# A change to a kernel

A Trainium2 kernel in raw Bass. Each change is traced through the code before it is run; then its result is given, and at the end why.

## The inputs

From the reference program:

~~~python
kernel_name = 'mk_xattn_seq_d2_seqx_r8_81db83'
~~~

The reference program's inputs, by name, type and shape:

~~~text
x: float32 [64, 64, 256]
ctx_2048: float32 [64, 64, 256]
mask_1x1xSxS2_fc1: float32 [1, 1, 64, 64]
mask_Bx1xSxS2_ff1: float32 [64, 1, 64, 64]
L0_xattn_ln1_s: float32 [256]
L0_xattn_ln1_b: float32 [256]
L0_xattn_w_qkv: float32 [256, 768]
L0_xattn_b_qkv: float32 [768]
L0_xattn_w_ao: float32 [256, 256]
L0_xattn_b_ao: float32 [256]
L0_xattn_ln2_s: float32 [256]
L0_xattn_ln2_b: float32 [256]
L0_xattn_w_q: float32 [256, 256]
L0_xattn_b_q: float32 [256]
L0_xattn_w_kv: float32 [256, 512]
L0_xattn_b_kv: float32 [512]
L0_xattn_w_co: float32 [256, 256]
L0_xattn_b_co: float32 [256]
L0_xattn_ln3_s: float32 [256]
L0_xattn_ln3_b: float32 [256]
L0_xattn_w1: float32 [256, 1024]
L0_xattn_b1: float32 [1024]
L0_xattn_w2: float32 [1024, 256]
L0_xattn_b2: float32 [256]
L1_xattn_ln1_w: float32 [256]
L1_xattn_ln1_b: float32 [256]
L1_xattn_ln2_w: float32 [256]
L1_xattn_ln2_b: float32 [256]
L1_xattn_maa_x: float32 [256]
L1_xattn_maa_w1: float32 [256, 160]
L1_xattn_maa_w2: float32 [5, 32, 256]
L1_xattn_maa_stack: float32 [1, 5, 256]
L1_xattn_time_decay: float32 [256]
L1_xattn_td_w1: float32 [256, 64]
L1_xattn_td_w2: float32 [64, 256]
L1_xattn_u: float32 [32, 8, 1]
L1_xattn_Wr: float32 [256, 256]
L1_xattn_Wk: float32 [256, 256]
L1_xattn_Wv: float32 [256, 256]
L1_xattn_Wg: float32 [256, 256]
L1_xattn_Wo: float32 [256, 256]
L1_xattn_gn_w: float32 [256]
L1_xattn_gn_b: float32 [256]
L1_xattn_ffn_maa_k: float32 [256]
L1_xattn_ffn_maa_r: float32 [256]
L1_xattn_Wfk: float32 [256, 256]
L1_xattn_Wfr: float32 [256, 256]
L1_xattn_Wfv: float32 [256, 256]
~~~

## The kernel

This version passes the check below. Parts that the changes do not touch are left out, as marked.

~~~python
import concourse.bass as bass
from concourse import mybir
from contextlib import ExitStack
import numpy as np
FP32 = mybir.dt.float32
ALU = mybir.AluOpType
ACT = mybir.ActivationFunctionType
AX = mybir.AxisListType
B, S, C = 64, 64, 256
P = 128
HALVES = C // P
TILES = B * S // P
# ... lines 13 to 18 left out
RH, RS = 32, 8
HPH = RH // HALVES
DM, DD, NMIX = 32, 64, 5
# ... lines 22 to 32 left out
def later(n):
    return not isinstance(n, int) or n > 0
class Core:
    pass
def semaphores(nc, ctx, *names):
    return [ctx.enter_context(nc.semaphore(n)) for n in names]
def col(core, name, i):
    return core.cols[:, COLS[name][0] + i:COLS[name][0] + i + 1]
# ... lines 41 to 43 left out
    whole = {name: (core.weights[name][:, :], dram[name]) for name in (*FIRST_WEIGHTS, *SECOND_WEIGHTS)}
    bias_rows = [(core.rows[:, n, :], dram["rows"][n:n + 1, :].partition_broadcast(P)) for n in range(3)]
    core.loads = {
        "tables": [(core.cols[:, :], dram["cols"]), (core.ident[:, :], dram["ident"]),
                   (core.parity[:, :, :], dram["parity"]), (core.self_mask[:, :], dram["self_mask"])],
        "qkv": [whole["w_qkv"]],
        "self": [*bias_rows, whole["w_ao"]],
        "cross": [(core.cross_mask[:, :], dram["cross_mask"]), whole["w_q"], whole["w_kv"], whole["w_co"]],
# ... lines 52 to 59 left out
    core.load_counts = {phase: 16 * len(group) for phase, group in core.loads.items()}
def attention(core, ctx):
# ... lines 62 to 76 left out
    def sb(name, shape):
        return ctx.enter_context(nc.sbuf_tensor(f"att_{name}", shape, FP32))
# ... lines 79 to 94 left out
    proj = core.banks[0]
# ... lines 96 to 112 left out
    def there(k, t):
        return not isinstance(t, int) or 0 <= k * TILES + t < ALL
# ... lines 115 to 204 left out
        pool.nop(nofuse=True)
# ... lines 206 to 566 left out
        for k, kind in enumerate(("self", "cross")):
# ... lines 568 to 576 left out
    parts = Core()
# ... lines 578 to 583 stand in the diff
CH = 2
RT = CH * P
RB = RT // S
RUNS = B * S // RT
JG = 2
# ... lines 589 to 602 stand in the diff
def late_phase(core, out):
    nc = core.nc
    w = core.w
    with ExitStack() as ctx:
        def sb(name, shape):
            return ctx.enter_context(nc.sbuf_tensor(f"late_{name}", shape, FP32))
# ... lines 609 to 619 left out
        sx = sb("sx", [P, HALVES, RB, S])
        xin = sb("xin", [P, HALVES, RT])
# ... lines 622 to 639 stand in the diff
        centred = core.shared[:, 13840:14352]
# ... lines 641 to 650 stand in the diff
        ch_relu = core.shared[:, 11280:11792]
# ... lines 652 to 660 left out
        def is_last(r):
# ... lines 662 to 685 stand in the diff
                    "norm_ready").split()
# ... lines 687 to 692 stand in the diff
        def norm_of(r):
            return [2 * r < stop for _, stop in NORMS].index(True) + 1
        def s_is(s, value):
            return isinstance(s, int) and s == value
        def there(r):
            return not isinstance(r, int) or 0 <= r < RUNS
# ... lines 699 to 708 left out
        def early(s):
            return isinstance(s, int) and s >= RUNS - 3
        def early_run(s, i):
            return CH * (s - (RUNS - 3)) + i
# ... lines 713 to 715 left out
# ... lines 716 to 721 stand in the diff
            sp.wait_ge(stored, 16 * RUNS)
        @block.gpsimd
        def _(pool):
# ... lines 725 to 738 left out
            def make_bonus(r, u):
                pool.wait_ge(copied, r * 3 + NR)
                if later(r):
                    pool.wait_ge(bonus_sum_ready, r)
                nc.gpsimd.tensor_tensor(bonus[:, :, :], rT[:, u, :, :],
                                        kT[:, u, :, :, :].rearrange("p h b t -> p h (b t)"),
# ... lines 745 to 754 stand in the diff
                pool.wait_ge(scanned, r * GROUPS_R + n + 1)
                half, _ = group(n)
                states = st[:, n, :, :, :].rearrange("p j b t -> p j (b t)")
                nc.gpsimd.tensor_tensor(states, states, rT[:, u, half, :].unsqueeze(1).to_broadcast([P, JG, RT]),
                                        ALU.mult).then_inc(pool_read_ready, 1)
# ... lines 760 to 809 left out
        def _(pe):
            attend, transpose_probs, transpose_heads, attention_out = att.tensor(pe)
            def mlp_transpose(g):
                pe.wait_ge(gxn_ready, g + 1)
                if later(g):
                    pe.wait_ge(mlp_x, g)
                for half in range(HALVES):
                    for c in range(CH):
                        a = half * RT + c * P
                        last = nc.tensor.transpose(mlp[:, a:a + P], gxn[:, c, half * P:(half + 1) * P], core.ident[:, :])
                last.then_inc(gxnT_ready, 1)
# ... lines 821 to 834 left out
            def down(g, part):
                c, lower = divmod(part, 2)
                if part == 0:
                    pe.wait_ge(gelu_ready, (g + 1) * HIDDEN)
                for h in range(lower * HIDDEN // 2, (lower + 1) * HIDDEN // 2):
                    last = nc.tensor.matmul(mlp[:, c * C:(c + 1) * C], hT[:, h, c * P:(c + 1) * P], w["w2"][:, h, :],
                                            start=(h == 0), stop=(h == HIDDEN - 1))
                if part == 3:
                    last.then_inc(down_ready, 1)
            def transpose(r):
                pe.wait_ge(xn_ready, r + 1)
                if later(r):
                    pe.wait_ge(decay_expd, r)
                for half in range(HALVES):
                    for c in range(CH):
                        a = half * RT + c * P
                        last = nc.tensor.transpose(small[:, a:a + P], xn[:, c, half * P:(half + 1) * P], core.ident[:, :])
                last.then_inc(xnT_ready, 1)
# ... lines 853 to 862 left out
            def mix_pair(r, m):
# ... lines 864 to 873 left out
                for half in range(HALVES):
                    for k, bank in ((m, even), (m + 1, odd)):
                        rows = slice(MIX[k] * DM, (MIX[k] + 1) * DM)
# ... lines 877 to 881 left out
            def mix_last(r):
                pe.wait_ge(mixed_ready, r * NMIX + NMIX - 2)
                for half in range(HALVES):
                    for c in range(CH):
                        a = half * RT + c * P
                        last = nc.tensor.matmul(even[:, a:a + P], core.maa_w2b[:, c, half * P:(half + 1) * P],
                                                mixer_b[:, :], start=True, stop=True)
                last.then_inc(mix_ready, 1)
            def project(r, m):
                pe.wait_ge(xm_ready, r * NMIX + m + 1)
                if m == NW:
                    pe.wait_ge(gelu_ready, runs_by(r + 3) * HIDDEN)
# ... lines 894 to 919 stand in the diff
                if later(r - 1):
                    pe.wait_ge(centred_ready, r - 1)
# ... lines 922 to 927 left out
            def bonus_sums(r):
# ... lines 929 to 954 stand in the diff
                    pe.wait_ge(pool_read_ready, (r + 1) * PER_SUM)
                else:
                    pe.wait_ge(read_ready, r * (GROUPS_R - PER_SUM) + (q + 1 - int(q > POOL_SUM)) * PER_SUM)
                if q == 0 and later(r):
                    pe.wait_ge(o_copied, r)
                for jl in range(JQ):
                    rows = slice(jl * RH, (jl + 1) * RH)
                    states = st[:, q * PER_SUM + jl // JG, jl % JG, :, :].rearrange("p b t -> p (b t)")
# ... lines 963 to 965 left out
            def transpose_o(r):
# ... lines 967 to 975 left out
                last.then_inc(oT_ready, 1)
            def transpose_on(r):
# ... lines 978 to 984 stand in the diff
                        last = nc.tensor.transpose(even[:, a:a + P], (on_last if is_last(r) else on)[:, c * C + half * P:c * C + (half + 1) * P],
                                                   core.ident[:, :])
                last.then_inc(onT_ready, 1)
            def project_out(r):
                pe.wait_ge(y_ready, r + 1)
                for c in range(CH):
                    for kb in range(HALVES):
                        a = kb * RT + c * P
                        last = nc.tensor.matmul(odd[:, c * C:(c + 1) * C], yT[:, a:a + P], w["WoT"][:, kb, :],
                                                start=(kb == 0), stop=(kb == HALVES - 1))
# ... lines 995 to 1069 stand in the diff
                    pe.wait_ge(mlp_x, RUNS)
                elif r == EARLY:
                    pe.wait_ge(gate_done, RUNS)
                elif r < EARLY and r % 2 == 0:
# ... lines 1074 to 1079 stand in the diff
                    pe.wait_ge(ch_xc_ready, r)
# ... lines 1081 to 1086 left out
            def ch_keys(r, u):
# ... lines 1088 to 1098 left out
                        last = nc.tensor.matmul(ch_bank("key", r)[:, half * RT:(half + 1) * RT],
                                                w["WfkT"][:, kb, half * P:(half + 1) * P], ch_xk[:, u, kb, :],
                                                start=(kb == 0), stop=(kb == HALVES - 1))
                last.then_inc(ch_key_ready, 1)
            def ch_receptances(r, u):
# ... lines 1104 to 1110 stand in the diff
                    for kb in range(HALVES):
                        last = nc.tensor.matmul(ch_bank("recept", r)[:, c * C:(c + 1) * C], ch_xr[:, u, kb, c * P:(c + 1) * P],
                                                w["WfrT"][:, kb, :], start=(kb == 0), stop=(kb == HALVES - 1))
                last.then_inc(ch_recept_ready, 1)
            def ch_values(r, u):
# ... lines 1116 to 1125 left out
                        last = nc.tensor.matmul(ch_bank("value", r)[:, c * C:(c + 1) * C], ch_kk[:, u, a:a + P],
                                                w["WfvT"][:, kb, :], start=(kb == 0), stop=(kb == HALVES - 1))
# ... lines 1128 to 1183 left out
        def _(act):
# ... lines 1185 to 1233 left out
            def mixer(r):
                act.wait_ge(mixer_ready, r + 1)
                nc.scalar.activation(mixer_a[:, :], small[:, 0:RT], ACT.Tanh)
                for c in range(CH):
                    rows = slice(c * DD, c * DD + DM)
                    last = nc.scalar.activation(mixer_b[rows, :], small[rows, RT:RT + P], ACT.Tanh)
                last.then_inc(mixer_tanh, 1)
            def copy(r, u, m):
                act.wait_ge(proj_ready, r * NMIX + m + 1)
                if m == NW:
                    nc.scalar.activation(decay_in[:, :], proj[:, 0:P], ACT.Tanh).then_inc(decay_tanh, 1)
# ... lines 1245 to 1271 stand in the diff
                    last = nc.scalar.activation(decay_exp[:, half * RB:(half + 1) * RB, :].rearrange("p b t -> p (b t)"),
                                                small[:, half * RT:(half + 1) * RT], ACT.Exp,
                                                bias=col(core, "time_decay", half))
                last.then_inc(decay_expd, 1)
# ... lines 1276 to 1283 left out
            def set_states(r, q):
                half, j0 = q % HALVES, q // HALVES * JQ
                if later(r):
                    act.wait_ge(summed, r * SUMS + q + 1 - SUMS)
                nc.scalar.activation(
                    st[:, q * PER_SUM:(q + 1) * PER_SUM, :, :, 0].rearrange("p n j b -> p (n j) b"),
                    core.state0[:, half * RS + j0:half * RS + j0 + JQ, ds(r, RB)], ACT.Copy).then_inc(first_states, 1)
            def square(r):
# ... lines 1292 to 1294 left out
                else:
                    src, dst = centred, squares
                    if later(r):
                        act.wait_ge(var_ready, r)
# ... lines 1299 to 1308 stand in the diff
                if there(s + 2):
                    act.wait_ge(moments_ready, s + 3)
                if there(s - 1):
                    act.wait_ge(var_ready, s)
# ... lines 1313 to 1366 left out
            def ch_tanh(r, u):
                act.wait_ge(ch_recept_ready, r + 1)
                if later(r - 1):
                    act.wait_ge(ch_out_ready, r - 1)
                nc.scalar.activation(ch_rr[:, u, :], ch_bank("recept", r), ACT.Tanh, scale=0.5).then_inc(ch_rr_ready, 1)
# ... lines 1372 to 1381 left out
            def body(s, u):
                if there(s):
                    copy(s, u, NG)
# ... lines 1385 to 1407 stand in the diff
                    for q in range(UPS):
# ... lines 1409 to 1424 left out
                if there(s + 1):
# ... lines 1426 to 1444 stand in the diff
                    invert_deviations(s)
# ... lines 1446 to 1451 left out
                if s_is(s, RUNS - 1):
# ... lines 1453 to 1466 stand in the diff
            def s_inverts(s):
# ... lines 1468 to 1487 left out
            square(RUNS - 2)
# ... lines 1489 to 1495 stand in the diff
            ch_square(EARLY + 1, 1)
# ... lines 1497 to 1522 left out
        def _(dve):
            def prepare():
                dve.wait_ge(core.loaded["recurrent"], core.load_counts["recurrent"])
# ... lines 1526 to 1533 stand in the diff
            def mlp_residual(g):
# ... lines 1535 to 1571 left out
            def gate(r, u):
                dve.wait_ge(gate_ready, r + 1)
                if later(r - 1):
# ... lines 1575 to 1597 stand in the diff
            def read(r, u, n):
                if n // PER_SUM == POOL_SUM:
                    return
                half, j0 = group(n)
                dve.wait_ge(scanned, r * GROUPS_R + n + 1)
# ... lines 1603 to 1627 stand in the diff
                dve.wait_ge(mean_ready, r + 1)
                if later(r) and not is_last(r):
                    dve.wait_ge(on_ready, r)
# ... lines 1631 to 1636 left out
            def sum_squares(r):
# ... lines 1638 to 1640 left out
                nc.vector.tensor_reduce(out=(var_last if is_last(r) else moments[:, 2 * CH:]).rearrange("p (c h) -> p c h", c=CH),
                                        in_=(squares_last if is_last(r) else squares)[:, :].rearrange("p (c j h) -> p c h j", c=CH, j=RS),
                                        op=ALU.add, axis=AX.X).then_inc(var_ready, 1)
            def apply_gate(r, u):
# ... lines 1645 to 1651 stand in the diff
                xs = core.x[:, ds(r, CH * C)]
                nc.vector.tensor_tensor(xs, odd, xs, ALU.add).then_inc(x_ready, 1)
# ... lines 1654 to 1696 left out
                nc.vector.scalar_tensor_tensor(out=ch_rr[:, u, :], in0=ch_rr[:, u, :], scalar=1.0, in1=ch_bank("value", r),
                                               op0=ALU.add, op1=ALU.mult).then_inc(ch_rv_ready, 1)
# ... lines 1699 to 1705 left out
                    ch_mix(s + 2, u)
# ... lines 1707 to 1714 stand in the diff
# ... lines 1715 to 1727 left out
                    if n == 1 and early(s):
# ... lines 1729 to 1734 stand in the diff
                        if there(s + 2) and not s_is(s, -2):
# ... lines 1736 to 1772 left out
            variances(att.first_mlp)
# ... lines 1774 to 1779 stand in the diff
# ... lines 1780 to 1806 left out
def build(nc, dram, out):
    core = Core()
    core.nc, core.dram = nc, dram
    with ExitStack() as ctx:
        def sb(name, shape, scope=ctx):
            return scope.enter_context(nc.sbuf_tensor(name, shape, FP32))
# ... lines 1813 to 1816 left out
        core.weights, core.w = {}, {}
        core.x = sb("x", [P, TILES * C])
        core.cols = sb("cols", [P, NCOLS])
        core.ident = sb("ident", [P, P])
        core.stats = sb("stats", [P, TILES * 6])
        core.norm_tmp = sb("norm_tmp", [P, 3, TILES])
        core.neg_mean = sb("neg_mean", [P, TILES])
        core.rstd = sb("rstd", [P, TILES])
        core.eps = sb("eps", [P, 1])
        core.psum = ctx.enter_context(nc.psum_tensor("psum", [P, 8 * 512], FP32))
        core.banks = [core.psum[:, i * 512:(i + 1) * 512] for i in range(8)]
        core.head_sum = sb("head_sum", [P, HALVES, P])
        core.maa_w2a, core.maa_w2b = sb("maa_w2a", [P, C]), sb("maa_w2b", [P, CH, C])
        core.td_w2 = sb("td_w2", [P, CH, C])
        core.state_rows = sb("state_rows", [P, 2, HALVES, B])
        core.state0 = sb("state0", [P, HALVES * RS, B])
        core.rows = sb("rows", [P, 3, C])
        weights({k: FIRST_WEIGHTS[k] for k in ("w1", "w2")}, ctx)
        weights(SECOND_WEIGHTS, ctx)
# ... lines 1836 to 1841 stand in the diff
        core.q_bias = sb("q_bias", [P, 2, HALVES])
        core.self_mask = sb("self_mask", [P, S])
        core.self_bias = sb("self_bias", [P, S])
        core.values = core.shared[:, 16912:18000].rearrange("p (u b r d) -> p u b r d", u=4, b=BPT, r=PAIRS)
# ... lines 1846 to 1850 left out
def lay_out(inputs):
# ... lines 1852 to 1857 left out
    def rows(w):
# ... lines 1859 to 1869 left out
    ctx = a["ctx_2048"]
# ... lines 1871 to 1908 left out
~~~

## The check

Each version is built for the chip and then run in the instruction-level simulator with its race detector on. The run must end, and the outputs must be finite and agree with the reference within bounds. A version can fail by a data race, a semaphore race, a deadlock, NaN or inf, wrong values, a read of memory that it has not written, or a refusal by the build. The simulator fills memory that was never written with NaN and refuses most reads of bytes that still belong to an earlier tile. The race detector takes semaphore waits and drains, with what follows from them, as order. Queue order serves between TensorE's matmuls and transposes, except in the row-tile case below; on another engine it does not order a compute instruction's write after an earlier compute instruction's read, whatever the distance. It also counts as data races, when nothing orders them, two engines on one PSUM bank and 32-partition quadrant, reads included; two matmuls from different row tiles of one tiling mode into one bank and quadrant; and two Pool instructions in which different Q7 cores both read or both write the same 16 partitions, the cores being counted from each operand's start partition. A wait on an engine's compute instruction covers its earlier compute instructions. Most reads of SBUF or PSUM bytes last written under another tensor's name are refused, padding included.

## Change 1, to the kernel above

~~~diff
--- before.py
+++ after.py
@@ -578,6 +578,7 @@
     parts.sync, parts.gpsimd, parts.tensor, parts.scalar, parts.vector = (
         sync_part, gpsimd_part, tensor_part, scalar_part, vector_part)
     parts.x_ready, parts.norm_ready, parts.first_mlp, parts.all = x_ready, norm_ready, FIRST_MLP, ALL
+    parts.bias_added = bias_added
     return parts
 MIX = (1, 2, 0, 3, 4)
 NW, NV, NK, NR, NG = range(NMIX)
@@ -589,14 +590,12 @@
 GROUPS_R = HALVES * RS // JG
 JQ = P // RH
 PER_SUM = JQ // JG
-PAIRS_J = RS // JG
-LAST_USE = [max(n for n in range(GROUPS_R) if n // PER_SUM // HALVES * JQ + n % PER_SUM * JG == JG * pair)
-            for pair in range(PAIRS_J)]
 POOL_SUM = 1
 SUMS = GROUPS_R * JG // JQ
 HIDDEN = F1 // P
 UPS = HIDDEN // 2
 EARLY = 6
+XM = 3
 def group(n):
     q, part = divmod(n, PER_SUM)
     return q % HALVES, q // HALVES * JQ + part * JG
@@ -622,18 +621,19 @@
         mixer_a = sb("mixer_a", [P, RT])
         mixer_b = sb("mixer_b", [P, P])
         mixed = sb("mixed", [P, 2, HALVES, RT])
-        xm = sb("xm", [P, 2, HALVES, RT])
+        xm = [*(sb(f"xm{i}", [P, HALVES, RT])[:, :, :] for i in range(2)),
+              core.shared[:, 13328:13840].rearrange("p (h t) -> p h t", h=HALVES)]
         decay_in = sb("decay_in", [P, P])
         decay_exp = sb("decay_exp", [P, HALVES * RB, S])
         gate_tanh = sb("gate_tanh", [P, HALVES * RT])
         gates = core.shared[:, 15888:16912].rearrange("p (a b) -> p a b", b=512)
         kT = core.shared[:, 18448:19472].rearrange("p (a b c d) -> p a b c d", b=2, c=4, d=64)
         rT = sb("rT", [P, 2, HALVES, RT])
-        v = core.shared[:, 16912:17936].rearrange("p (a b c) -> p a b c", b=2, c=256)
-        v_rep = core.shared[:, 4096:8192].rearrange("p (a b c) -> p a b c", b=8, c=256)
+        vT = core.shared[:, 16912:17936].rearrange("p (a b c) -> p a b c", b=2, c=256)
+        v_rep = core.shared[:, 4096:8192].rearrange("p (q j t) -> p q j t", q=SUMS, j=JQ)
         wT = sb("wT", [P, 2, HALVES, JG, RB, S])
         bonus = core.shared[:, 17936:18448].rearrange("p (a b) -> p a b", b=256)
-        u_sum = sb("u_sum", [P, HALVES, RH])
+        u_sum = core.rows[:, 0, :].rearrange("p (h n) -> p h n", h=HALVES)
         bonus_v = core.shared[:, 11792:12816].rearrange("p (a b) -> p a b", b=512)
         st = core.shared[:, 0:4096].rearrange("p (a b c d) -> p a b c d", b=2, c=4, d=64)
         o = core.shared[:, 15376:15888]
@@ -641,10 +641,9 @@
         squares = core.shared[:, 14352:14864]
         mean = sb("mean", [P, CH * RH])
         on = core.shared[:, 12816:13328]
-        onT = core.shared[:, 13328:13840]
         yT = core.shared[:, 14864:15376]
         small, even, odd, proj, o_bank, mlp = (core.banks[i] for i in (3, 4, 5, 2, 0, 1))
-        v_banks = core.banks[6:8]
+        k_bank, r_bank = core.banks[6:8]
         ch_xn = core.shared[:, 8192:9216].rearrange("p (a b c) -> p a b c", b=2, c=256)
         ch_xc = core.shared[:, 9216:10256].rearrange("p (a b c d) -> p a b c d", b=2, c=4, d=65)
         ch_sx = core.shared[:, 10256:11280].rearrange("p (a b c d) -> p a b c d", b=2, c=4, d=64)
@@ -662,24 +661,24 @@
             return isinstance(r, int) and r == RUNS - 1
         def ch_bank(stage, r):
             if stage == "tr" and r in (EARLY, EARLY + 1):
-                return (proj, v_banks[1])[r - EARLY]
+                return (proj, k_bank)[r - EARLY]
             if stage == "tr":
                 return mlp
-            return mlp if r < EARLY else {"key": proj, "recept": v_banks[0], "value": v_banks[1]}[stage]
+            return mlp if r < EARLY else {"key": proj, "recept": r_bank, "value": k_bank}[stage]
         names = ("gxn_ready gxnT_ready gln_ready up_ready gelu_ready down_ready mlp_bias mlp_x run_stats_ready moments_ready "
                  "logged rstd_ready shift_ready "
                  "xn_ready xnT_ready xa_ready u_ready sx_ready xin_ready mixer_ready mixer_tanh mix_ready mixed_ready "
                  "xm_ready decay_ready decay_tanh proj_ready copied gate_ready gate_done decay_expd w_ready "
-                 "bonus_ready bonus_sum_ready bonus_v_ready v_ready vj_ready kv_ready scanned read_ready pool_read_ready summed "
-                 "first_states o_copied oT_ready o_ready mean_ready centred_ready sq_ready var_ready on_ready onT_ready "
+                 "bonus_ready bonus_sum_ready bonus_v_ready v_written kv_ready scanned read_ready pool_read_ready summed "
+                 "first_states o_copied oT_ready mean_ready centred_ready sq_ready var_ready on_ready onT_ready "
                  "onT_copied y_ready out_ready x_ready moments_cleared mixer_cleared").split()
         sem = dict(zip(names, semaphores(nc, ctx, *(f"late_{n}" for n in names))))
         (gxn_ready, gxnT_ready, gln_ready, up_ready, gelu_ready, down_ready, mlp_bias, mlp_x, run_stats_ready, moments_ready,
          logged, rstd_ready, shift_ready,
          xn_ready, xnT_ready, xa_ready, u_ready, sx_ready, xin_ready, mixer_ready, mixer_tanh, mix_ready, mixed_ready,
          xm_ready, decay_ready, decay_tanh, proj_ready, copied, gate_ready, gate_done, decay_expd, w_ready,
-         bonus_ready, bonus_sum_ready, bonus_v_ready, v_ready, vj_ready, kv_ready, scanned, read_ready, pool_read_ready, summed,
-         first_states, o_copied, oT_ready, o_ready, mean_ready, centred_ready, sq_ready, var_ready, on_ready, onT_ready,
+         bonus_ready, bonus_sum_ready, bonus_v_ready, v_written, kv_ready, scanned, read_ready, pool_read_ready, summed,
+         first_states, o_copied, oT_ready, mean_ready, centred_ready, sq_ready, var_ready, on_ready, onT_ready,
          onT_copied, y_ready, out_ready, x_ready, moments_cleared, mixer_cleared) = (sem[n] for n in names)
         ch_names = ("xn_ready xnT_ready xc_ready sx_ready mixed_ready key_ready relu_ready kk_ready recept_ready rr_ready "
                     "value_ready rv_ready out_ready stored stats_ready norm_step norm_var norm_logged norm_rstd "
@@ -687,6 +686,7 @@
         (ch_xn_ready, ch_xnT_ready, ch_xc_ready, ch_sx_ready, ch_mixed_ready, ch_key_ready, ch_relu_ready, ch_kk_ready,
          ch_recept_ready, ch_rr_ready, ch_value_ready, ch_rv_ready, ch_out_ready, stored, stats_ready, norm_step, norm_var,
          norm_logged, norm_rstd, norm_ready) = semaphores(nc, ctx, *(f"ch_{n}" for n in ch_names))
+        v_loaded = semaphores(nc, ctx, *(f"late_v_part{q}_loaded" for q in range(SUMS)))
         NORMS = ((0, (RUNS - 6) * CH), ((RUNS - 6) * CH, (RUNS - 3) * CH), ((RUNS - 3) * CH, RUNS * CH))
         att = attention(core, ctx)
         block = ctx.enter_context(nc.Block())
@@ -716,6 +716,32 @@
         @block.sync
         def _(sp):
             att.sync(sp)
+            def spread_values(r, u):
+                sp.wait_ge(copied, r * 3 + NV)
+                sp.nop(nofuse=True)
+                if later(r):
+                    for q in range(SUMS):
+                        sp.wait_ge(v_loaded[q], 16 * r)
+                        sp.nop(nofuse=True)
+                for jl in range(JQ):
+                    sp.dma_start(core.v_rows[:, :, jl, :].rearrange("q h t -> h q t"),
+                                 vT[jl * RH:(jl + 1) * RH, u, :, :]).then_inc(v_written, 16)
+                sp.wait_ge(v_written, 16 * JQ * r + 16 * JQ)
+                sp.nop(nofuse=True)
+                for q in range(SUMS):
+                    half, jq = q % HALVES, q // HALVES
+                    if later(r):
+                        sp.wait_ge(kv_ready, (r - 1) * GROUPS_R + (q + 1) * PER_SUM)
+                        sp.nop(nofuse=True)
+                    sp.dma_start(v_rep[:, q, :, :].rearrange("p j t -> p (j t)"),
+                                 core.v_rows[jq, half * HPH:(half + 1) * HPH, :, :].rearrange("h j t -> h (j t)")
+                                 .unsqueeze(1).to_broadcast([HPH, RS, JQ * RT])).then_inc(v_loaded[q], 16)
+            sp.wait_ge(att.x_ready, att.all)
+            spread_values(0, 0)
+            spread_values(1, 1)
+            with sp.Fori(1, RUNS // 2) as i:
+                spread_values(2 * i, 0)
+                spread_values(2 * i + 1, 1)
             with sp.Fori(0, RUNS) as s:
                 sp.wait_ge(ch_out_ready, s + 1)
                 sp.dma_start(out[:, ds(s, CH * C)], core.x[:, ds(s, CH * C)]).then_inc(stored, 16)
@@ -745,10 +771,10 @@
                                         ALU.mult).then_inc(bonus_ready, 1)
             def mix(r, m):
                 pool.wait_ge(mixed_ready, r * NMIX + m + 1)
-                if m >= 2:
-                    pool.wait_ge(proj_ready, r * NMIX + m - 1)
+                if m >= XM:
+                    pool.wait_ge(proj_ready, r * NMIX + m - XM + 1)
                 nc.gpsimd.tensor_tensor(
-                    xm[:, m % 2, :, :].rearrange("p h (b t) -> p (h b) t", t=S),
+                    xm[m % XM].rearrange("p h (b t) -> p (h b) t", t=S),
                     mixed[:, m % 2, :, :].rearrange("p h (b t) -> p (h b) t", t=S),
                     xa[:, :, :, 1:S + 1].rearrange("p h b t -> p (h b) t"), ALU.add).then_inc(xm_ready, 1)
             def read(r, u, n):
@@ -894,26 +920,26 @@
                     for kb in range(HALVES):
                         for c in range(CH):
                             last = nc.tensor.matmul(proj[c * DD:(c + 1) * DD, 0:P], w["td_w1"][:, kb, :],
-                                                    xm[:, m % 2, kb, c * P:(c + 1) * P],
+                                                    xm[m % XM][:, kb, c * P:(c + 1) * P],
                                                     start=(kb == 0), stop=(kb == HALVES - 1))
                     last.then_inc(proj_ready, 1)
                     return
                 if m == NV:
                     pe.wait_ge(decay_tanh, r + 1)
-                else:
-                    pe.wait_ge(copied, r * 3 + m - 1)
-                if m == NV:
-                    for c in range(CH):
-                        for kb in range(HALVES):
-                            last = nc.tensor.matmul(proj[:, c * C:(c + 1) * C], xm[:, m % 2, kb, c * P:(c + 1) * P],
-                                                    w["WvT"][:, kb, :], start=(kb == 0), stop=(kb == HALVES - 1))
-                    last.then_inc(proj_ready, 1)
-                    return
-                name = {NK: "WkT", NR: "WrT", NG: "WgT"}[m]
+                elif m == NG:
+                    pe.wait_ge(copied, r * 3 + NV)
+                elif later(r):
+                    pe.wait_ge(copied, (r - 1) * 3 + m)
+                    if m == NK:
+                        pe.wait_ge(kv_ready, r * GROUPS_R)
+                    else:
+                        pe.wait_ge(read_ready, r * (GROUPS_R - PER_SUM))
+                name = {NV: "WvT", NK: "WkT", NR: "WrT", NG: "WgT"}[m]
+                bank = {NV: proj, NK: k_bank, NR: r_bank, NG: proj}[m]
                 for half in range(HALVES):
                     for kb in range(HALVES):
-                        last = nc.tensor.matmul(proj[:, half * RT:(half + 1) * RT], w[name][:, kb, half * P:(half + 1) * P],
-                                                xm[:, m % 2, kb, :], start=(kb == 0), stop=(kb == HALVES - 1))
+                        last = nc.tensor.matmul(bank[:, half * RT:(half + 1) * RT], w[name][:, kb, half * P:(half + 1) * P],
+                                                xm[m % XM][:, kb, :], start=(kb == 0), stop=(kb == HALVES - 1))
                 last.then_inc(proj_ready, 1)
             def decay(r):
                 pe.wait_ge(decay_tanh, r + 1)
@@ -929,26 +955,13 @@
                 pe.wait_ge(bonus_ready, r + 1)
                 pe.wait_ge(u_ready, 1)
                 if later(r - 1):
-                    pe.wait_ge(onT_copied, r - 1)
+                    pe.wait_ge(y_ready, r - 1)
                 else:
                     pe.wait_ge(mixed_ready, (r + 1) * NMIX)
-                for c in range(CH):
-                    for half in range(HALVES):
-                        last = nc.tensor.matmul(even[:, c * RH:(c + 1) * RH], bonus[:, half, c * P:(c + 1) * P],
-                                                u_sum[:, half, :], start=(half == 0), stop=(half == HALVES - 1))
+                for half in range(HALVES):
+                    last = nc.tensor.matmul(even[:, 0:RT], u_sum[:, half, :], bonus[:, half, :],
+                                            start=(half == 0), stop=(half == HALVES - 1))
                 last.then_inc(bonus_sum_ready, 1)
-            def spread(r, u, n):
-                half, j0 = group(n)
-                if half == 0:
-                    pe.wait_ge(v_ready, r * PAIRS_J + j0 // JG + 1)
-                if later(r) or n >= 2:
-                    pe.wait_ge(kv_ready, r * GROUPS_R + n - 1)
-                for jj in range(JG):
-                    for c in range(CH):
-                        a = jj * RT + c * P
-                        last = nc.tensor.transpose(v_banks[n % 2][:, a:a + P],
-                                                   v_rep[:, c, j0 + jj, half * P:(half + 1) * P], core.ident[:, :])
-                last.then_inc(vj_ready, 1)
             def sum_heads(r, q):
                 half, jq = q % HALVES, q // HALVES
                 if q == POOL_SUM:
@@ -978,7 +991,7 @@
                 pe.wait_ge(on_ready, r + 1)
                 pe.wait_ge(mixed_ready, runs_by(r + 3) * NMIX)
                 if is_last(r):
-                    pe.wait_ge(onT_copied, r)
+                    pe.wait_ge(y_ready, r)
                 for half in range(HALVES):
                     for c in range(CH):
                         a = half * RT + c * P
@@ -995,75 +1008,73 @@
                 last.then_inc(out_ready, 1)
             def body(s, u):
                 old, now, mixing, norm, mlp_run = there(s - 1), there(s), there(s + 1), there(s + 2), there(s + 3)
-                for n in range(GROUPS_R):
-                    if now:
-                        spread(s, u, n)
-                    if n == 0:
-                        if there(s - 2):
-                            transpose_on(s - 2)
-                        if now:
-                            project(s, NG)
-                        if early(s - 1):
-                            ch_values(early_run(s - 1, 1), 1)
-                    if n == 1:
-                        if now:
-                            bonus_sums(s)
-                        if there(s - 2):
-                            project_out(s - 2)
-                        if mlp_run:
-                            mlp_transpose(s + 3)
-                        if mixing:
-                            mixer(s + 1)
-                        if early(s):
-                            ch_transpose(early_run(s, 0), 0)
-                        if old:
-                            sum_heads(s - 1, 2)
-                            sum_heads(s - 1, 3)
-                    if n == 2:
-                        if mlp_run:
-                            up(s + 3, 0)
-                            up(s + 3, 1)
-                        if mixing:
-                            mix_pair(s + 1, 0)
-                        if early(s):
-                            ch_transpose(early_run(s, 1), 1)
-                    if n == 3:
-                        if old:
-                            transpose_o(s - 1)
-                        if mlp_run:
-                            up(s + 3, 2)
-                            up(s + 3, 3)
-                    if n == 4 and early(s):
-                        ch_keys(early_run(s, 0), 0)
-                    if n == 4 and mixing:
-                        mix_pair(s + 1, 2)
-                        project(s + 1, NW)
-                    if n == 4 and now:
-                        sum_heads(s, 0)
-                        sum_heads(s, 1)
-                    if n == 4 and early(s):
-                        ch_receptances(early_run(s, 0), 0)
-                    if n == 5 and mixing:
-                        project(s + 1, NV)
-                        mix_last(s + 1)
-                    if n == 5 and early(s):
-                        ch_values(early_run(s, 0), 0)
-                    if n == 6:
-                        if mixing:
-                            decay(s + 1)
-                            project(s + 1, NK)
-                        if s_is(s, RUNS - 1):
-                            ch_transpose(EARLY, 0)
-                        if early(s):
-                            ch_keys(early_run(s, 1), 1)
-                    if n == 7 and mixing:
-                        project(s + 1, NR)
-                    if n == 7 and early(s):
-                        ch_receptances(early_run(s, 1), 1)
-                    if n >= 4 and mlp_run:
-                        down(s + 3, n - 4)
-                    if n == 7 and norm:
-                        transpose(s + 2)
+                if there(s - 2):
+                    transpose_on(s - 2)
+                if now:
+                    project(s, NR)
+                    project(s, NG)
+                if early(s - 1):
+                    ch_values(early_run(s - 1, 1), 1)
+                if mlp_run:
+                    mlp_transpose(s + 3)
+                if mixing:
+                    mixer(s + 1)
+                if early(s):
+                    ch_transpose(early_run(s, 0), 0)
+                if now:
+                    bonus_sums(s)
+                if there(s - 2):
+                    project_out(s - 2)
+                if old:
+                    sum_heads(s - 1, 2)
+                    sum_heads(s - 1, 3)
+                if mlp_run:
+                    up(s + 3, 0)
+                    up(s + 3, 1)
+                if mixing:
+                    mix_pair(s + 1, 0)
+                if early(s):
+                    ch_transpose(early_run(s, 1), 1)
+                if old:
+                    transpose_o(s - 1)
+                if mlp_run:
+                    up(s + 3, 2)
+                    up(s + 3, 3)
+                if early(s):
+                    ch_keys(early_run(s, 0), 0)
+                if mixing:
+                    mix_pair(s + 1, 2)
+                    project(s + 1, NW)
+                if now:
+                    sum_heads(s, 0)
+                    sum_heads(s, 1)
+                if early(s):
+                    ch_receptances(early_run(s, 0), 0)
+                if mixing:
+                    project(s + 1, NV)
+                    decay(s + 1)
+                if mlp_run:
+                    down(s + 3, 0)
+                if mixing:
+                    mix_last(s + 1)
+                if early(s):
+                    ch_values(early_run(s, 0), 0)
+                if mlp_run:
+                    down(s + 3, 1)
+                if s_is(s, RUNS - 1):
+                    ch_transpose(EARLY, 0)
+                if early(s):
+                    ch_keys(early_run(s, 1), 1)
+                if mlp_run:
+                    down(s + 3, 2)
+                if norm:
+                    transpose(s + 2)
+                if early(s):
+                    ch_receptances(early_run(s, 1), 1)
+                if mlp_run:
+                    down(s + 3, 3)
+                if mixing:
+                    project(s + 1, NK)
             def ch_transpose(r, u):
                 pe.wait_ge(ch_xn_ready, r + 1)
                 if r == 0:
@@ -1074,6 +1085,7 @@
                     pe.wait_ge(ch_rv_ready, r)
                 elif r == EARLY + 1:
                     pe.wait_ge(kv_ready, RUNS * GROUPS_R)
+                    pe.wait_ge(copied, RUNS * 3)
                 elif r == EARLY + 2:
                     pe.wait_ge(ch_rv_ready, EARLY)
                 else:
@@ -1104,7 +1116,8 @@
                 if r < EARLY:
                     pe.wait_ge(ch_relu_ready, r + 1)
                 elif r == EARLY:
-                    pe.wait_ge(kv_ready, RUNS * GROUPS_R - 1)
+                    pe.wait_ge(read_ready, RUNS * (GROUPS_R - PER_SUM))
+                    pe.wait_ge(copied, RUNS * 3)
                 else:
                     pe.wait_ge(ch_rr_ready, r)
                 for c in range(CH):
@@ -1245,27 +1258,15 @@
                 elif m == NG:
                     nc.scalar.activation(gate_tanh[:, :], proj, ACT.Tanh, scale=0.5).then_inc(gate_ready, 1)
                 elif m == NK:
-                    nc.scalar.activation(kT[:, u, :, :, :].rearrange("p h b t -> p (h b t)"), proj,
+                    nc.scalar.activation(kT[:, u, :, :, :].rearrange("p h b t -> p (h b t)"), k_bank,
                                          ACT.Copy).then_inc(copied, 1)
                 elif m == NR:
-                    nc.scalar.activation(rT[:, u, :, :].rearrange("p h t -> p (h t)"), proj, ACT.Copy).then_inc(copied, 1)
+                    nc.scalar.activation(rT[:, u, :, :].rearrange("p h t -> p (h t)"), r_bank, ACT.Copy).then_inc(copied, 1)
                 else:
-                    nc.scalar.activation(v[:, u, :, :].rearrange("p c n -> p (c n)"), proj, ACT.Copy).then_inc(copied, 1)
-            def repeat_values(r, u, pair):
-                act.wait_ge(copied, r * 3 + NV)
-                if later(r):
-                    act.wait_ge(vj_ready, (r - 1) * GROUPS_R + LAST_USE[pair] + 1)
-                for jj in range(JG):
-                    j = pair * JG + jj
-                    last = nc.scalar.activation(v_rep[:, :, j, :].rearrange("p c (h i) -> p c h i", i=RS),
-                                                v[:, u, :, j * RH:(j + 1) * RH].unsqueeze(3).to_broadcast([P, CH, RH, RS]),
-                                                ACT.Copy)
-                last.then_inc(v_ready, 1)
-            def copy_o(r):
-                act.wait_ge(summed, (r + 1) * SUMS)
-                if later(r):
-                    act.wait_ge(oT_ready, r)
-                nc.scalar.activation(o[:, :], o_bank, ACT.Copy).then_inc(o_copied, 1)
+                    if later(r - 1):
+                        act.wait_ge(bonus_v_ready, r - 1)
+                        act.wait_ge(v_written, 16 * JQ * (r - 1))
+                    nc.scalar.activation(vT[:, u, :, :].rearrange("p c n -> p (c n)"), proj, ACT.Copy).then_inc(copied, 1)
             def decay(r):
                 act.wait_ge(decay_ready, r + 1)
                 for half in range(HALVES):
@@ -1299,10 +1300,8 @@
                 nc.scalar.activation(dst[:, :], src[:, :], ACT.Square, scale=RS ** -0.5).then_inc(sq_ready, 1)
             def copy_on(r):
                 act.wait_ge(onT_ready, r + 1)
-                if later(r):
-                    act.wait_ge(y_ready, r)
-                for half in range(HALVES):
-                    last = nc.scalar.activation(onT[:, half * RT:(half + 1) * RT], even[:, half * RT:(half + 1) * RT],
+                for half in range(HALVES):
+                    last = nc.scalar.activation(even[:, half * RT:(half + 1) * RT], even[:, half * RT:(half + 1) * RT],
                                                 ACT.Identity, scale=col(core, "gn_w", half), bias=col(core, "gn_b", half))
                 last.then_inc(onT_copied, 1)
             def invert_deviations(s):
@@ -1385,23 +1384,15 @@
                 if s_is(s, RUNS - 3):
                     ch_normalise(0, 0)
                     ch_normalise(1, 1)
-                if there(s) and not early(s):
-                    repeat_values(s, u, 2)
-                    repeat_values(s, u, 3)
                 if there(s + 3):
                     mlp_copy_in(s + 3)
                 if there(s + 1):
                     mixer(s + 1)
                 if early(s):
                     ch_copy_in(early_run(s, 0), 0)
-                if there(s - 1):
-                    copy_o(s - 1)
-                    if there(s):
-                        set_states(s, 2)
-                        set_states(s, 3)
-                if early(s):
-                    repeat_values(s, u, 2)
-                    repeat_values(s, u, 3)
+                if there(s - 1) and there(s):
+                    set_states(s, 2)
+                    set_states(s, 3)
                 if there(s + 4):
                     mlp_normalise(s + 4)
                 if there(s + 3):
@@ -1426,19 +1417,15 @@
                     if later(s + 1):
                         set_states(s + 1, 0)
                     copy(s + 1, 1 - u, NV)
-                    repeat_values(s + 1, 1 - u, 0)
                     if later(s + 1):
                         set_states(s + 1, 1)
                 if not s_is(s, RUNS - 1):
                     nc.scalar.preload_act_table_set("natural_log_exp_and_others")
                 if there(s + 1):
                     decay(s + 1)
-                    copy(s + 1, 1 - u, NK)
                     make_decays(s + 1, 1 - u)
                 if early(s) and s < RUNS - 1:
                     ch_square(early_run(s, 1), 1)
-                if there(s + 1):
-                    repeat_values(s + 1, 1 - u, 1)
                 if s_is(s, -2):
                     invert_attention(att.first_mlp)
                 if s_inverts(s):
@@ -1453,14 +1440,16 @@
                     ch_copy_in(EARLY, 0)
                     ch_normalise(EARLY + 1, 1)
                     ch_square(EARLY - 1, 1)
+                if early(s):
+                    ch_tanh(early_run(s, 1), 1)
+                if there(s + 2):
+                    copy_in(s + 2)
+                if there(s + 1):
+                    copy(s + 1, 1 - u, NK)
+                if there(s - 1) and not s_is(s, RUNS - 1):
+                    copy_on(s - 1)
                 if there(s + 1):
                     copy(s + 1, 1 - u, NR)
-                if early(s):
-                    ch_tanh(early_run(s, 1), 1)
-                if there(s - 1) and not s_is(s, RUNS - 1):
-                    copy_on(s - 1)
-                if there(s + 2):
-                    copy_in(s + 2)
                 if early(s) and s < RUNS - 1:
                     ch_normalise(early_run(s + 1, 0), 0)
                     ch_normalise(early_run(s + 1, 1), 1)
@@ -1489,7 +1478,6 @@
             ch_normalise(EARLY + 2, 0)
             ch_copy_in(EARLY + 1, 1)
             ch_square(EARLY, 0)
-            copy_o(RUNS - 1)
             ch_tanh(EARLY, 0)
             ch_copy_in(EARLY + 2, 0)
             ch_normalise(EARLY + 3, 1)
@@ -1526,8 +1514,9 @@
                 nc.vector.memset(mixer_b[:, :], 0.0).then_inc(mixer_cleared, 1)
                 nc.vector.memset(moments[:, :], 1.0).then_inc(moments_cleared, 1)
                 nc.vector.memset(wT[:, :, :, :, :, 0].rearrange("p u h j b -> p (u h j b)"), 0.0)
-                for half in range(HALVES):
-                    last = nc.vector.tensor_scalar(u_sum[:, half, :], core.head_sum[:, half, 0:RH], col(core, "u", half), None,
+                dve.wait_ge(att.bias_added, TILES)
+                for half in range(HALVES):
+                    last = nc.vector.tensor_scalar(u_sum[:, half, :], core.head_sum[:, half, :], col(core, "u", half), None,
                                                    ALU.mult)
                 last.then_inc(u_ready, 1)
             attention_residual, divide, spreads, variances, shifts = att.vector(dve, prepare)
@@ -1575,23 +1564,25 @@
                     dve.wait_ge(y_ready, r - 1)
                 nc.vector.scalar_tensor_tensor(out=gates[:, u, :], in0=gate_tanh[:, :], scalar=1.0, in1=proj,
                                                op0=ALU.add, op1=ALU.mult).then_inc(gate_done, 1)
-            def recur(r, u, n):
-                scan(r, u, n)
-                read(r, u, n)
+            def key_values(r, n):
+                half, j0 = group(n)
+                if n == 0:
+                    dve.wait_ge(copied, r * 3 + NK)
+                if n % PER_SUM == 0:
+                    dve.wait_ge(v_loaded[n // PER_SUM], 16 * r + 16)
+                    dve.wait_ge(first_states, r * SUMS + n // PER_SUM + 1)
+                nc.vector.tensor_tensor(
+                    st[:, n, :, :, 1:S],
+                    v_rep[:, n // PER_SUM, n % PER_SUM * JG:(n % PER_SUM + 1) * JG, :].rearrange(
+                        "p j (b t) -> p j b t", t=S)[:, :, :, 0:S - 1],
+                    k_bank[:, half * RT:(half + 1) * RT].rearrange("p (b t) -> p b t", t=S)[:, :, 0:S - 1]
+                    .unsqueeze(1).to_broadcast([P, JG, RB, S - 1]),
+                    ALU.mult).then_inc(kv_ready, 1)
             def scan(r, u, n):
                 half, j0 = group(n)
-                g = r * GROUPS_R + n
-                dve.wait_ge(vj_ready, g + 1)
+                dve.wait_ge(kv_ready, r * GROUPS_R + n + 1)
                 if n == 0:
-                    dve.wait_ge(copied, r * 3 + NK)
                     dve.wait_ge(w_ready, r + 1)
-                if n % PER_SUM == 0:
-                    dve.wait_ge(first_states, r * SUMS + n // PER_SUM + 1)
-                nc.vector.tensor_tensor(
-                    st[:, n, :, :, 1:S], v_banks[n % 2].rearrange("p (j b t) -> p j b t", j=JG, t=S)[:, :, :, 0:S - 1],
-                    kT[:, u, half, :, 0:S - 1].unsqueeze(1).to_broadcast([P, JG, RB, S - 1]),
-                    ALU.mult).then_inc(kv_ready, 1)
-                dve.wait_ge(kv_ready, g + 1)
                 states = st[:, n, :, :, :].rearrange("p j b t -> p (j b t)")
                 nc.vector.tensor_tensor_scan(states, wT[:, u, half, :, :, :].rearrange("p j b t -> p (j b t)"), states,
                                              0.0, ALU.mult, ALU.add).then_inc(scanned, 1)
@@ -1603,25 +1594,24 @@
                 if n == 0:
                     dve.wait_ge(copied, r * 3 + NR)
                 states = st[:, n, :, :, :].rearrange("p j b t -> p j (b t)")
-                nc.vector.tensor_tensor(states, states, rT[:, u, half, :].unsqueeze(1).to_broadcast([P, JG, RT]),
+                nc.vector.tensor_tensor(states, states, r_bank[:, half * RT:(half + 1) * RT].unsqueeze(1).to_broadcast([P, JG, RT]),
                                         ALU.mult).then_inc(read_ready, 1)
             def add_bonus(r, u):
                 dve.wait_ge(bonus_sum_ready, r + 1)
                 dve.wait_ge(copied, r * 3 + NV)
                 if later(r - 1):
-                    dve.wait_ge(o_ready, r - 1)
+                    dve.wait_ge(o_copied, r - 1)
                 nc.vector.tensor_tensor(
-                    bonus_v[:, u, :].rearrange("p (c j h) -> p c j h", c=CH, j=RS),
-                    v[:, u, :, :].rearrange("p c (j h) -> p c j h", j=RS),
-                    even[:, 0:CH * RH].rearrange("p (c h) -> p c h", c=CH).unsqueeze(2).to_broadcast([P, CH, RS, RH]),
-                    ALU.mult).then_inc(bonus_v_ready, 1)
+                    bonus_v[:, u, :].rearrange("p (q t) -> p q t", q=HALVES), vT[:, u, :, :],
+                    even[:, 0:RT].unsqueeze(1).to_broadcast([P, HALVES, RT]), ALU.mult).then_inc(bonus_v_ready, 1)
+            def add_heads(r, u):
+                dve.wait_ge(summed, (r + 1) * SUMS)
+                dve.wait_ge(bonus_v_ready, r + 1)
+                if later(r):
+                    dve.wait_ge(oT_ready, r)
+                nc.vector.tensor_tensor(o[:, :], o_bank, bonus_v[:, u, :], ALU.add).then_inc(o_copied, 1)
             def centre(r, u):
                 dve.wait_ge(oT_ready, r + 1)
-                dve.wait_ge(bonus_v_ready, r + 1)
-                if is_last(r):
-                    dve.wait_ge(centred_ready, r)
-                nc.vector.tensor_tensor(small, small, bonus_v[:, u, :], ALU.add).then_inc(o_ready, 1)
-                dve.wait_ge(o_ready, r + 1)
                 nc.vector.tensor_reduce(out=mean[:, :].rearrange("p (c h) -> p c h", c=CH),
                                         in_=small.rearrange("p (c j h) -> p c h j", c=CH, j=RS),
                                         op=ALU.add, axis=AX.X).then_inc(mean_ready, 1)
@@ -1645,7 +1635,7 @@
                 dve.wait_ge(onT_copied, r + 1)
                 if later(r):
                     dve.wait_ge(out_ready, r)
-                nc.vector.scalar_tensor_tensor(out=yT[:, :], in0=onT[:, :], scalar=0.5, in1=gates[:, u, :], op0=ALU.mult,
+                nc.vector.scalar_tensor_tensor(out=yT[:, :], in0=even, scalar=0.5, in1=gates[:, u, :], op0=ALU.mult,
                                                op1=ALU.mult).then_inc(y_ready, 1)
             def add_residual(r):
                 dve.wait_ge(out_ready, r + 1)
@@ -1707,8 +1697,12 @@
             def body(s, u):
                 if s_is(s, -1):
                     shifts(att.first_mlp)
+                if there(s):
+                    key_values(s, 0)
                 for n in range(GROUPS_R):
                     if there(s):
+                        if n + 1 < GROUPS_R:
+                            key_values(s, n + 1)
                         scan(s, u, n)
                     if s_is(s, RUNS - 3) and n == 0:
                         ch_shifts(0)
@@ -1729,6 +1723,8 @@
                         add_residual(s - 2)
                     if n == 1 and there(s):
                         gate(s, u)
+                    if n == 2 and there(s - 1):
+                        add_heads(s - 1, 1 - u)
                     if n == 2:
                         if there(s - 2) and not early(s):
                             add_residual(s - 2)
@@ -1774,6 +1770,7 @@
             bodies(dve, body)
             centre(RUNS - 2, 0)
             ch_finish(EARLY - 1, 1)
+            add_heads(RUNS - 1, 1)
             make_stats(RUNS - 3)
             sum_squares(RUNS - 2)
             ch_variances(1)
@@ -1836,6 +1833,7 @@
         [core.ones_set] = semaphores(nc, ctx, "ones_set")
         phases = ("tables", "qkv", "self", "cross", "gelu", "recurrent")
         core.loaded = dict(zip(phases, semaphores(nc, ctx, *(f"{phase}_weights_loaded" for phase in phases))))
+        core.v_rows = nc.dram_tensor("v_rows", [HALVES, RH, JQ, RT], FP32, kind="Internal").ap()
         core.shared = sb("shared", [P, 19472])
         core.cross_mask, core.cross_bias = core.shared[:, 4096:6144], core.shared[:, 6144:8192]
         core.parity = sb("parity", [P, 2, BPT])
~~~

### Trace

1. Diff, in order:
 - `parts.bias_added` is exported; `XM = 3`; `LAST_USE` and `PAIRS_J` go.
 - `xm` has three buffers, the third on shared 13328:13840, formerly `onT`.
 - `v` becomes `vT` (16912:17936); `v_rep` is viewed `(q j t)`; `u_sum` moves to `core.rows[:, 0, :]`; banks 6 and 7 become `k_bank` and `r_bank`.
 - `v_ready`, `vj_ready`, `o_ready` go; `v_written` and `v_loaded[0..3]` arrive.
 - SP: `spread_values`, through DRAM `v_rows`.
 - Pool: `mix` waits three back.
 - TensorE: K and R get own banks, V is computed transposed, `spread` goes, `bonus_sums` fills `even[:, 0:256]`, body reordered.
 - ScalarE: `repeat_values` and `copy_o` go, `copy_on` works in place, copies reordered.
 - VectorE: `key_values` split from `scan`, `add_heads` new, `centre` shortened, `apply_gate` reads `even`.

2. Sizes: GROUPS_R = 8, JQ = 4, PER_SUM = 2, SUMS = 4, RUNS = 16, HPH = 16. Two `xm` tensors of 512 words replace one of 1024, and the old `u_sum` goes, so SBUF does not grow.

3. Does the third `xm` buffer get overwritten early? For m = 3 the wait is `r * 5 + 1`, projection 0 done; for m = 4 it is `r * 5 + 2`. These are the previous users of buffers 0 and 1. Across runs, `mix(r+1, 0)` needs `mixed_ready`, hence `mix_pair(r+1, 0)`, which TensorE issues after `project(r, NR)` and `project(r, NG)`. The Trainium skill's TensorE page states that matmuls complete in program order. Closed. Earlier attention use of 13328:13840 is in left-out lines.

4. Do projections still count correctly? Body s ends with NW, NV, NK of s+1; body s+1 opens with NR, NG. That is 0..4 in order. NG writes `proj` after `copied >= r*3+1`, V copied. NW of the next run follows `xm_ready`, behind VectorE's mixing; `gate` stands at n = 1 of the earlier work.

5. `k_bank`: `project(r, NK)` waits `copied, (r-1)*3+2` and `kv_ready, 8r`, so both readers of run r-1 are finished. `r_bank` waits `copied, (r-1)*3+3` and `read_ready, 6r`. Do ScalarE and VectorE read one bank together? `key_values` at n = 0 waits `copied, r*3+NK`; `read` at n = 0 waits `copied, r*3+NR`. No overlap. For r = 0 there is no wait against attention's banks; the old `spread(0, ...)` had none either, but it came slightly later, and attention's end lies in unseen lines.

6. Value layout: old `v[:, u, :, j*RH:(j+1)*RH]` shows channel = j*32+h. Transposed, half jq and partition jl*32+h hold j = 4jq+jl. The first DMAs write `v_rows[:, h, jl, :]` from those 32 rows; the second gives partition h'*8+i head half*16+h', matching the old `(h i)` repeat. `n // 2` and `(n % 2) * 2` pick the same pair as `group(n)`: n = 5 gives q = 2, half 0, j0 = 6; jq = 1, jj 2..3. Equal. Element counts of the broadcast DMA agree: 16*8*1024 = 128*1024; whether the builder accepts the differing split is not shown.

7. DMA order: run r issues four row writes and waits 64(r+1), the full total, as the skill's DMA page demands. r = 0: 64; r = 7: 512; r = 15: 1024. The next run's writes wait every `v_loaded[q] >= 16r`, so DRAM rows have been read. Loading part q waits `kv_ready, (r-1)*8+2(q+1)`, covering groups 2q and 2q+1. Each `v_loaded[q]` has one DMA in flight. Could increments of different runs meet a wait? No: each run's issue follows the earlier total. The mask region 4096:8192 is protected by `sp.wait_ge(att.x_ready, att.all)`.

8. `vT` slot reuse: ScalarE waits `bonus_v_ready, r-1` and `v_written, 64(r-1)`; at r = 2 that is 1 and 64, run 0's reader and its DMAs.

9. States: `key_values` overwrites `st` after `first_states, 4r+q+1`, and `set_states` waits `summed, 4r+q+1-4`, so TensorE's previous reading is over. `scan` waits `kv_ready` for its own group.

10. `even`: `transpose_on(s-2)`, `copy_on` in place after `onT_ready`, `apply_gate` after `onT_copied`, then `bonus_sums(s)` after `y_ready, s-1`, which is run s-2 finished. For s = 0 and 1 no such transpose precedes and `mixed_ready` covers. For the last run `transpose_on` waits `y_ready, r`. The removed `onT` waits have no remaining buffer to guard.

11. Bonus arithmetic: `u_sum` as stationary 128x128 and `bonus` as moving 128x256 fit a bank. Partition jl*32+h needs head h, so columns of `head_sum` must repeat every 32; its load is left out, but it is allocated 128 wide. `o` and `bonus_v` share `(jq, t)` columns, so adding before `transpose_o` equals adding after.

12. `u_sum` overwrites bias row 0 after `bias_added >= 32`. Whether that count means all uses of row 0, and where `prepare` stands, are in unseen lines; one full pass of TILES fits a bias applied in self-attention only.

13. `add_heads(r)` waits `summed`, `bonus_v_ready` and `oT_ready, r`; the next `sum_heads(r, 0)` waits `o_copied, r`. `add_bonus` waits `o_copied, r-1` for its slot. `centre` no longer writes `small`, so the removed `centred_ready` wait guarded a vanished write.

14. Is there a circular wait? VectorE at n = 2 of body s needs `sum_heads(s-1, 3)`, which TensorE issues after `bonus_sums(s)` and `project_out(s-2)`; these need ScalarE's NR copy from its body s-1 and the earlier gate. ScalarE's `copy_on(s-1)` and `copy(s+1, NR)` wait for TensorE's body s+1 opening, in that same order. `project(s+1, NK)` needs `kv_ready, 8(s+1)`, whose waits lie earlier. `set_states(s, 2)` precedes `key_values(s, 4)`. No cycle appears; the tail's TensorE order is left out.

15. Late banks: `ch_transpose(EARLY+1)` adds `copied, 48` for `k_bank`; `ch_receptances(EARLY)` waits `read_ready, 96` and `copied, 48`. Both readers are covered.

16. Forecast: no printed line gives a certain fault. The riskiest new access is the reload of `v_rep` over live values, closed by `sp.wait_ge(kv_ready, (r - 1) * GROUPS_R + (q + 1) * PER_SUM)`. Remaining doubt lies in `bias_added` and attention's unseen use of banks 6 and 7. A pass is expected.

Verdict before the run: it passes the check (chance of passing: 73 in 100).

### Result

The version passed the check. It also gave the right result on a Trainium2 chip.

## Why change 1 passed

A near version failed with a data race:

~~~text
RaceCondition: Single-core race (core 0)
WRITE(v_rows) without proper synchronization with prior op READ(v_rows) that updates late_v_part3_loaded to 16, but this WRITE only waited on late_v_part3_loaded >= 0. Both are SDMA packets (numbered per (queue, engine) ring, over the whole run, in the order their producers registered them): prior is packets on HWDGE queue of SP (qSPDynamicHW) engines 0,1,2,3,4,5,6,7,8,9,10,11,12,13,14,15 (#113 on engine 0); current is packets on HWDGE queue of SP (qSPDynamicHW) engines 0,1,2,3,4,5,6,7,8,9,10,11,12,13,14,15 (#114 on engine 0): the two DMAs spray these bytes over their engines differently (or t [cut]
[cut]
~~~

From that version to this one:

~~~diff
--- before.py
+++ after.py
@@ -720,4 +720,8 @@
                 sp.wait_ge(copied, r * 3 + NV)
                 sp.nop(nofuse=True)
+                if later(r):
+                    for q in range(SUMS):
+                        sp.wait_ge(v_loaded[q], 16 * r)
+                        sp.nop(nofuse=True)
                 for jl in range(JQ):
                     sp.dma_start(core.v_rows[:, :, jl, :].rearrange("q h t -> h q t"),
~~~

The easiest break is the one DRAM buffer `v_rows`, used by every run. Run 0 ends by issuing four loads that read it; run 1 begins with four DMAs that write it. The `copied, r * 3 + NV` wait shows that ScalarE has filled `vT`, and `v_written` counts the row writes; neither counts a load. What orders the rewrite is `sp.wait_ge(v_loaded[q], 16 * r)`, run for each q in `range(SUMS)`: at r = 1 each of the four semaphores must reach 16, the full count of its single DMA of run 0.

The near version lacks only these lines. Its message names a READ of `v_rows` that updates `late_v_part3_loaded` to 16 and a WRITE that waited only for `>= 0`. Part 3 is the last load before the next run's writes, likely run 0's load against a run 1 row write.

The deciding rule is the Trainium skill's DMA page, for two DMAs that spray the bytes over the engines differently: across engines nothing orders them, on one queue too, and a full completion count does. The message agrees, since both are on SP's queue and spray the bytes over the engines differently.

The skill therefore makes the hazard real on a chip; no chip run of the near version is shown.

The trace in hindsight. The forecast was right. Step 7 decided it: it says the next run's writes wait for every `v_loaded[q] >= 16r`, so the rows have been read. Recounted, that is 16 at r = 1 and 240 at r = 15, with one DMA per semaphore and run. Step 16 put the reload of `v_rep` first, while the near version broke at `v_rows`, which step 7 had already closed. Step 3 (earlier use of 13328:13840), step 4 (`proj` after `gate`), step 5 (banks 6 and 7 after attention), step 6 (the broadcast split), step 11 (`head_sum` contents), step 12 (`bias_added`) and step 14 (the tail) rested on left-out lines or a guess. The pass settles these for the checker; the chip run adds a right result.

To carry over. When a kernel stages data through one DRAM buffer that each iteration rewrites, check that the next iteration's write DMAs are ordered after every earlier read DMA, for example by a wait for its full completion count. Issue on the same queue does not order them when they spray the bytes over the engines differently.
